# A change to a kernel

A Trainium2 kernel in raw Bass. Each change is traced through the code before it is run; then its result is given, and at the end why.

## The inputs

From the reference program:

~~~python
kernel_name = 'mk_gps_d2_gnn_r32_1842f0'
~~~

The reference program's inputs, by name, type and shape:

~~~text
x: float32 [625, 1024]
src: int32 [10625]
dst: int32 [10625]
edge_weight: float32 [10625]
L0_gnn_W: float32 [1024, 1024]
L0_mix_gamma1: float32 [1024]
L0_mix_beta1: float32 [1024]
L0_mix_wq: float32 [1024, 16, 64]
L0_mix_wk: float32 [1024, 16, 64]
L0_mix_wv: float32 [1024, 16, 64]
L0_mix_wo: float32 [16, 64, 1024]
L0_mix_w1: float32 [1024, 128]
L0_mix_b1: float32 [128]
L0_mix_w2: float32 [128, 1024]
L0_mix_b2: float32 [1024]
L0_ffn_gate_w: float32 [1024, 8]
L0_ffn_gate_up_w: float32 [8, 1024, 128]
L0_ffn_down_w: float32 [8, 64, 1024]
L1_gnn_rms_w: float32 [1024]
L1_gnn_W_down: float32 [1024, 256]
L1_gnn_Wl: float32 [256, 256]
L1_gnn_Wr: float32 [256, 256]
L1_gnn_att: float32 [4, 64]
L1_gnn_W_up: float32 [256, 1024]
L1_mix_Wq: float32 [1024, 1024]
L1_mix_Wk: float32 [1024, 1024]
L1_mix_Wv: float32 [1024, 1024]
L1_mix_Wo: float32 [1024, 1024]
L1_mix_bo: float32 [1024]
L1_mix_proj: float32 [266, 64]
L1_ffn_gate_w: float32 [16, 1024]
L1_ffn_We1: float32 [16, 511, 1024]
L1_ffn_be1: float32 [16, 511]
L1_ffn_We3: float32 [16, 511, 1024]
L1_ffn_be3: float32 [16, 511]
L1_ffn_We2: float32 [16, 1023, 512]
L1_ffn_be2: float32 [16, 1023]
L1_ffn_Ws1: float32 [1023, 1024]
L1_ffn_bs1: float32 [1023]
L1_ffn_Ws3: float32 [1023, 1024]
L1_ffn_bs3: float32 [1023]
L1_ffn_Ws2: float32 [1023, 1024]
L1_ffn_bs2: float32 [1023]
~~~

## The kernel

This version passes the check below. Parts that the changes do not touch are left out, as marked.

~~~python
from contextlib import ExitStack
import concourse.bass as bass
from concourse import mybir
F32 = mybir.dt.float32
BF16 = mybir.dt.bfloat16
F32R = mybir.dt.float32r
F16 = mybir.dt.float16
I32 = mybir.dt.int32
ACT = mybir.ActivationFunctionType
ALU = mybir.AluOpType
AX = mybir.AxisListType
P = 128
N = 625
T = 5
R = N // T
D = 1024
K = D // P
HALF = 512
HEADS, DH = 16, 64
EB = 85
EDGES = EB * R
M = 266
# ... lines 23 to 26 left out
SLOTS_W = 6
BLK = 128
NBLK = (2 * N + NE1 * (BLK - 1)) // BLK
PAIRS = (NBLK + 1) // 2
AHEAD = 2 * PAIRS + 2
TOKEN_PIECES = ((0, 313), (313, 312))
class Steps:
    def __init__(self, sem):
        self.sem, self.n = sem, 0
    def mark(self, ins, by=1):
        ins.then_inc(self.sem, by)
        self.n += by
        return self.n
# ... lines 40 to 51 left out
class Ring:
    def __init__(self, banks, filled, emptied):
        self.banks, self.filled, self.emptied = banks, filled, emptied
        self.made = self.taken = 0
    def produce(self, pe):
        if self.made >= len(self.banks):
            pe.wait_ge(self.emptied, self.made - len(self.banks) + 1)
        self.made += 1
        return self.banks[(self.made - 1) % len(self.banks)]
    def consume(self, eng):
        self.taken += 1
        eng.wait_ge(self.filled, self.taken)
        return self.banks[(self.taken - 1) % len(self.banks)]
    def wait_empty(self, eng):
        if self.made:
            eng.wait_ge(self.emptied, self.made)
class Weights:
    def __init__(self, ring, loaded):
        self.ring, self.loaded = ring, loaded
        self.sources, self.slot_of, self.issued, self.taken, self.freed = [], [], 0, 0, []
    def loads(self, slot, n):
        return self.slot_of[:n].count(slot)
    def issue(self, sp, until=None):
        while self.issued < (len(self.sources) if until is None else until):
            n, src = self.issued, self.sources[self.issued]
            slot = self.slot_of[n]
            if self.loads(slot, n):
                last = max(m for m in range(n) if self.slot_of[m] == slot)
                if last >= len(self.freed):
                    break
                sp.wait_ge(*self.freed[last])
            sp.dma_start(self.ring[:, slot, 0:src.shape[1]], src).then_inc(self.loaded[slot], 16)
            self.issued += 1
    def free(self, sem, value):
        self.freed.append((sem, value))
    def take(self, pe):
        slot = self.slot_of[self.taken]
        pe.wait_ge(self.loaded[slot], 16 * (self.loads(slot, self.taken) + 1))
        self.taken += 1
        return self.ring[:, slot, :]
def tok(t):
    return slice(t * R, (t + 1) * R)
def gps_kernel(nc, a, out):
    ctx = ExitStack()
    with ctx:
        def sem(name):
            return ctx.enter_context(nc.semaphore(name))
        def sb(name, shape, dt=F32, scope=ctx):
            return scope.enter_context(nc.sbuf_tensor(name, shape, dt))
        def dram(name, shape, dt=F32):
# ... lines 102 to 108 stand in the diff
        xn3_d = dram("xn3_d", (N, D))
        token_d = dram("token_d", (AHEAD * BLK, 1), I32)
        routed_d = dram("routed_d", (2 * PAIRS * BLK, D))
        wring = sb("wring", [P, SLOTS_W, 4096])
        ident = sb("ident", [P, P])
        ones = sb("ones", [P, P])
        res = sb("res", [R, T, D])
# ... lines 116 to 120 left out
        gb = sb("gb", [P, 3, K])
        proj = sb("proj", [P, M])
        banks = [ctx.enter_context(nc.psum_tensor(f"bank{i}", [P, HALF], F32)) for i in range(8)]
        d_filled, d_emptied = sem("d_filled"), sem("d_emptied")
        s_filled, s_emptied = sem("s_filled"), sem("s_emptied")
        dring = Ring(banks[0:4], d_filled, d_emptied)
        sring = Ring(banks[4:8], s_filled, s_emptied)
        wt = Weights(wring, [sem(f"weights_in_{i}") for i in range(SLOTS_W)])
        consts_in = sem("consts_in")
        consts_made = sem("consts_made")
        dve_step = Steps(sem("dve_step"))
        pool_step = Steps(sem("pool_step"))
        ln_var, ln_root = sem("ln_var"), sem("ln_root")
# ... lines 134 to 140 stand in the diff
            + [a["L0_wo"][i] for i in range(2)] + [a["L0_mlp"]]
            + [a["L0_gate_up"][i] for i in range(2)] + [a["L0_down"]]
            + [a["L1_gnn_in"]]
            + [a["L1_Wq"][i] for i in range(2)] + [a["L1_Wk"][i] for i in range(2)]
            + [a["L1_Wv"][i] for i in range(2)] + [a["L1_Wo"][i] for i in range(2)]
            + [a["L1_W_up"]]
# ... lines 147 to 153 stand in the diff
            eng.wait_ge(steps.sem, steps.n)
        def dve_norm_scale(v, eps, rms=False):
            if rms:
                dve_step.mark(v.tensor_tensor(var_eps[:], mv[:, :, 0], mv[:, :, 0], ALU.mult))
                after(v, dve_step)
# ... lines 159 to 167 left out
        def dve_half_stats(v, src, t, h):
            dve_step.mark(v.bn_stats(stats[:, t, h, :], src[:, t, h * HALF:(h + 1) * HALF]))
        def dve_row_stats(v, src, halves_done=False):
# ... lines 171 to 178 left out
        def dve_add_to_res(v):
            for t, cols, bank in rows_tiles(v):
                v.tensor_tensor(res[:, t, cols], bank, res[:, t, cols], ALU.add).then_inc(d_emptied, 1)
                v.wait_ge(d_emptied, dring.taken)
                dve_half_stats(v, res, t, cols.start // HALF)
        def dve_layer_norm(v, src, dst, eps, halves_done=False):
            dve_row_stats(v, src, halves_done)
            dve_norm_scale(v, eps)
            for t in range(T):
                normed.mark(v.tensor_scalar(dst[:, t, :], src[:, t, :], mv[:, t, 0:1], rstd[:, t:t + 1],
                                            ALU.subtract, ALU.mult))
        act_calls = [0]
        def act_ln_root(s):
            act_calls[0] += 1
            s.wait_ge(ln_var, act_calls[0])
            s.activation(root[:], var_eps[:], ACT.Sqrt).then_inc(ln_root, 1)
        def pe_transposes(pe, src, chunks=K):
# ... lines 196 to 208 left out
        def evac_transposes(eng, ring, parity, dst, put, chunks=K, scaled=False):
# ... lines 210 to 222 left out
        def pe_wait_evacuated(pe):
            dring.wait_empty(pe)
            sring.wait_empty(pe)
        def pe_gemm_rows(pe, act_t, halves=2, chunks=K, beside=None):
# ... lines 227 to 238 left out
        def pe_gemm_cols(pe, act_t, halves=2, chunks=K, ring=dring):
# ... lines 240 to 249 left out
        def pe_gemm_slot(pe, act_t, chunks):
            w = wt.take(pe)
            for h in range(2):
                for t in range(T):
# ... lines 254 to 258 left out
                    ins.then_inc(d_filled, 1)
            wt.free(dring.filled, dring.made)
        def rows_tiles(v, halves=2):
            for h in range(halves):
                for t in range(T):
                    yield t, slice(h * HALF, (h + 1) * HALF), dring.consume(v)[0:R, :]
        def cols_tiles(eng, halves=2, ring=dring):
            for m in range(4 * halves):
                for at, n in TOKEN_PIECES:
                    yield m, slice(at, at + n), ring.consume(eng)[:, 0:n]
# ... lines 269 to 314 stand in the diff
                pe.wait_ge(normed.sem, T)
                pe_transposes(pe, res)
                pe_wait_evacuated(pe)
# ... lines 318 to 460 stand in the diff
                        ins = pe.matmul(bank[:, 0:PAIR], kp[:, t, p * P:(p + 1) * P],
                                        vplus[:, t, 2 * p:2 * p + 2, :].rearrange("r h d -> r (h d)"),
                                        start=(t == 0), stop=(t == T - 1))
                    ins.then_inc(d_filled, 1)
                pe_wait_evacuated(pe)
                for t in range(T):
                    for p0, n in GROUPS:
                        bank = dring.produce(pe)
                        for p in range(p0, p0 + n):
                            ins = pe.matmul(bank[0:R, (p - p0) * PAIR:(p - p0 + 1) * PAIR], q_t[:, p, tok(t)],
                                            kvs[:, p, :], start=True, stop=True)
                        ins.then_inc(d_filled, 1)
                pe_wait_evacuated(pe)
# ... lines 474 to 490 stand in the diff
                    v.tensor_copy(kvs[DH:P, p, DH + 1:PAIR], bank[DH:P, DH + 1:PAIR]).then_inc(d_emptied, 1)
                for t in range(T):
                    for p0, n in GROUPS:
                        bank = dring.consume(v)[0:R, 0:n * PAIR].rearrange("r (h d) -> r h d", d=DH + 1)
# ... lines 495 to 497 left out
                        v.tensor_tensor(kp[:, t, hs.start * DH:hs.stop * DH].rearrange("r (h d) -> r h d", d=DH),
                                        bank[:, :, 0:DH], den[:, hs].unsqueeze(2).to_broadcast([R, 2 * n, DH]),
                                        ALU.mult).then_inc(d_emptied, 1)
                evac_transposes(v, dring, 0, ln1_t, lambda o, i, k: v.tensor_copy(o, i))
# ... lines 502 to 521 stand in the diff
                w = wt.take(pe)
                for at, n in TOKEN_PIECES:
                    bank = sring.produce(pe)
                    for k in range(K):
# ... lines 526 to 563 stand in the diff
                s.wait_ge(bias_in, 32)
                evac_transposes(s, sring, 1, q_t, lambda o, i, k: s.activation(
                    o, i, ACT.Identity, scale=gb[:, 0, k:k + 1], bias=gb[:, 1, k:k + 1]), scaled=True)
                for at, n in TOKEN_PIECES:
                    bank = sring.consume(s)
# ... lines 569 to 584 stand in the diff
        x_t = sb("x_t", [P, K, N], scope=s5)
        rows = sb("rows", [R, T, D], scope=s5)
        gate8 = sb("gate8", [P, K * NE0], scope=s5)
        gu = sb("gu", [R, T, 2 * NE0 * FF0], scope=s5)
# ... lines 589 to 592 left out
        silu_done = Steps(sem("silu_done"))
        def pe_logits(pe, act_t, gate, ne):
# ... lines 595 to 599 left out
            ins.then_inc(d_filled, 1)
        def dve_top2(v, r, ne, call):
            def step(ins):
                dve_step.mark(ins)
                after(v, dve_step)
# ... lines 605 to 608 left out
            v.tensor_tensor(r.p[:], bank, per_row(r.top[:, 0, :]), ALU.subtract).then_inc(d_emptied, 1)
            v.wait_ge(d_emptied, dring.taken)
            v.sem_inc(router_sem[0], 1)
# ... lines 612 to 637 left out
            def _(pool):
                pool_rank(pool, router, NE0)
# ... lines 640 to 679 left out
            def _(s):
                act_ln_root(s)
                evac_transposes(s, sring, 1, x_t, lambda o, i, k: s.activation(o, i, ACT.Copy))
                act_router(s, router, 1)
                s.wait_ge(d_emptied, gu_tiles[0])
                for t in range(T):
                    silu_done.mark(s.activation(sg[:, t, :].rearrange("r (e c) -> r e c", c=FF0),
                                                gu[:, t, :].rearrange("r (e c) -> r e c", c=2 * FF0)[:, :, 0:FF0],
                                                ACT.Silu))
                evac_transposes(s, sring, 1, x_t, lambda o, i, k: s.activation(o, i, ACT.Copy), chunks=4)
            @block.sync
            def _(sp):
                sp.dma_start(gate8[:], a["gate8"]).then_inc(consts_in, 16)
                wt.issue(sp)
# ... lines 694 to 704 left out
        with nc.Block() as block:
            @block.tensor
            def _(pe):
# ... lines 708 to 721 left out
                for t in range(T):
# ... lines 723 to 728 left out
                    ins.then_inc(d_filled, 1)
                wt.free(dring.filled, dring.made)
            @block.vector
            def _(v):
                dve_layer_norm(v, res, rows1, 1e-5, halves_done=True)
                evac_transposes(v, dring, 0, x1_t, lambda o, i, k: v.tensor_copy(o, i))
                v.wait_ge(d_emptied, turned_tiles[0])
                v.wait_ge(s_emptied, turned_tiles[1])
                for k in range(0, K, 2):
                    v.tensor_scalar(g_t[:, k, :], x1_t[:, k, :], gb[:, 2, k:k + 1], None, ALU.mult).then_inc(g_made, 1)
# ... lines 739 to 741 left out
                for m in range(2):
                    for at, n in TOKEN_PIECES:
                        bank = dring.consume(v)
                        v.tensor_copy(down_t[:, m, at:at + n], bank[:, 0:n]).then_inc(d_emptied, 1)
                for t in range(T):
                    v.tensor_scalar(xlr[:, t, :], dring.consume(v)[0:R, :], rstd[:, t:t + 1], None, ALU.mult)\
                        .then_inc(d_emptied, 1)
            @block.scalar
            def _(s):
                act_ln_root(s)
                evac_transposes(s, sring, 1, x1_t, lambda o, i, k: s.activation(o, i, ACT.Copy))
                s.wait_ge(d_emptied, turned_tiles[0])
                s.wait_ge(s_emptied, turned_tiles[1])
                for k in range(1, K, 2):
                    s.activation(g_t[:, k, :], x1_t[:, k, :], ACT.Copy, scale=gb[:, 2, k:k + 1]).then_inc(g_made, 1)
                act_ln_root(s)
            @block.sync
            def _(sp):
                dring.wait_empty(sp)
# ... lines 761 to 768 stand in the diff
        gat_buf = wring[:, 3:6, :].rearrange("p s c -> p (s c)")
        gat_at = [0]
        def carve(floats, rows=R):
            gat_at[0] += floats
# ... lines 773 to 792 left out
        gat_step, gat_consts = Steps(sem("gat_step")), sem("gat_consts")
# ... lines 794 to 796 left out
        def gather_group(pool, g):
            if g >= 2:
                pool.wait_ge(group_used, g - 1)
            for j in range(GB):
                b = g * GB + j
                for table, index, to in ((xl_d, src1_i, gl), (xr_d, dst1_i, gr)):
                    if g < GROUPS_E:
                        pool.indirect_dma_start(
                            out=to[:, g % 2, j, :], out_offset=None, in_=table,
                            in_offset=bass.IndirectOffsetOnAxis(ap=index[:, b:b + 1], axis=0))\
# ... lines 807 to 867 left out
        with nc.Block() as block:
# ... lines 869 to 883 left out
            def _(pe):
# ... lines 885 to 896 left out
                for side in range(2):
                    bank = dring.produce(pe)
                    for k in range(K):
                        pe.wait_ge(squared.sem, side * K + k + 1)
                        at = HEADS - 2 - 2 * k
                        for t in range(T):
                            ins = pe.matmul(bank[0:R, t * SEL:(t + 1) * SEL], sq[:, k % 2, tok(t)],
                                            pair_sel[:, at:at + SEL], start=(k == 0 and t == 0), stop=(k == K - 1),
                                            skip_group_check=True)
# ... lines 906 to 960 left out
            def _(sp):
                sp.dma_start(src1_i, a["src"]).then_inc(gat_in, 16)
                sp.dma_start(dst1_i, a["dst"]).then_inc(gat_in, 16)
                sp.dma_start(att_b, a["att"].to_broadcast([R, HID])).then_inc(gat_in, 16)
                wt.issue(sp)
# ... lines 966 to 969 left out
        MC = 89
# ... lines 971 to 1153 left out
            def _(sp):
                sp.wait_ge(hsem["q_used"], UNITS)
                sp.dma_start(bo, a["L1_bo"].to_broadcast([R, D]).rearrange("r (a c) -> r a c", a=2)).then_inc(bias_in, 16)
                wt.issue(sp)
# ... lines 1158 to 1236 left out
            def _(s):
                s.wait_ge(seg_step, EBL * (GH + 1) + 2)
                act_out.mark(s.activation(logit, logit, ACT.Exp))
                for b in range(EBL):
                    s.wait_ge(msg_made.sem, b + 1)
                    if b >= 3:
                        s.wait_ge(msg_used.sem, b - 2)
                    msg_rounded.mark(s.activation(msg_hi[:, b % 3, :], msg[:, b % 3, :], ACT.Copy))
# ... lines 1245 to 1270 left out
            def _(sp):
                wt.issue(sp, until=FFN_LOADS)
# ... lines 1273 to 1291 left out
        before = sb("before", [R, T + 1, NE1], scope=s12)
# ... lines 1293 to 1355 left out
                def step(ins):
                    dve_step.mark(ins)
                    after(v, dve_step)
# ... lines 1359 to 1510 left out
        with nc.Block() as block:
# ... lines 1512 to 1597 left out
            def _(s):
# ... lines 1599 to 1604 left out
                def routed(j, i, p, first):
                    s.wait_ge(biases_in[p], 32 * i + 32)
                    s.wait_ge(g_filled, j + 1)
                    for c in range(4):
                        ins = s.activation(gate_t[:, p, c, :], bank_g[:, c * BLK:(c + 1) * BLK], ACT.Silu,
                                           bias=b13[:, p, c:c + 1])
# ... lines 1611 to 1620 left out
            def _(pool):
                def gather(j, s, index):
                    pool.indirect_dma_start(out=picked[:, s, :], out_offset=None, in_=xn3_d,
                                            in_offset=bass.IndirectOffsetOnAxis(ap=index, axis=0))\
# ... lines 1625 to 1637 left out
                pairs = pair_loop(pool, routed)
# ... lines 1639 to 1667 left out
        with nc.Block() as block:
            @block.gpsimd
            def _(pool):
                for t in range(T):
                    for n in range(2):
                        pool.indirect_dma_start(out=picks[:, n, t, :], out_offset=None, in_=routed_d,
                                                in_offset=bass.IndirectOffsetOnAxis(ap=slot_i[:, n, t:t + 1], axis=0))\
                            .then_inc(picks_in[t], 16)
            @block.vector
            def _(v):
                def step(ins):
                    dve_step.mark(ins)
                    after(v, dve_step)
# ... lines 1681 to 1760 left out
            def _(sp):
                for t in range(T):
                    sp.wait_ge(joined.sem, joined.n - T + t + 1)
                    sp.dma_start(out[tok(t), :], res[:, t, :]).then_inc(out_in, 16)
                sp.wait_ge(out_in, 16 * T)
# ... lines 1766 to 1773 left out
def arrays_of(x, src, dst, edge_weight, **w):
    import numpy as np
    w = {k: np.asarray(v) for k, v in w.items()}
    z = np.zeros
    f = np.float32
    r = {}
# ... lines 1780 to 1786 stand in the diff
    r["L0_mlp"] = np.concatenate([_chunked(w["L0_mix_w1"]), w["L0_mix_w2"]], 1)
    r["gb"] = np.stack([_columns(w["L0_mix_gamma1"]), _columns(w["L0_mix_beta1"]), _columns(w["L1_gnn_rms_w"])], 1)
    r["gate8"] = _chunked(w["L0_ffn_gate_w"])
    r["gate16"] = _chunked(w["L1_ffn_gate_w"].T)
# ... lines 1791 to 1828 left out
~~~

## The check

Each version is built for the chip and then run in the instruction-level simulator with its race detector on. The run must end, and the outputs must be finite and agree with the reference within bounds. A version can fail by a data race, a semaphore race, a deadlock, NaN or inf, wrong values, a read of memory that it has not written, or a refusal by the build. The simulator fills memory that was never written with NaN and refuses most reads of bytes that still belong to an earlier tile. The race detector takes semaphore waits and drains, with what follows from them, as order. Queue order serves between TensorE's matmuls and transposes, except in the row-tile case below; on another engine it does not order a compute instruction's write after an earlier compute instruction's read, whatever the distance. It also counts as data races, when nothing orders them, two engines on one PSUM bank and 32-partition quadrant, reads included; two matmuls from different row tiles of one tiling mode into one bank and quadrant; and two Pool instructions in which different Q7 cores both read or both write the same 16 partitions, the cores being counted from each operand's start partition. A wait on an engine's compute instruction covers its earlier compute instructions. Most reads of SBUF or PSUM bytes last written under another tensor's name are refused, padding included.

## Change 1, to the kernel above

~~~diff
--- before.py
+++ after.py
@@ -102,7 +102,10 @@
             return nc.dram_tensor(name, shape, dt, kind="Internal").ap()
         def scope():
             return ctx.enter_context(ExitStack())
-        agg_d = dram("agg_d", (N, D))
+        TABLE_ROWS = P * 3072
+        tables_d = [dram(f"table{i}_d", (TABLE_ROWS, 2)) for i in range(2)]
+        pairs_d = dram("pairs_d", (N, 2 * N))
+        pid_d = dram("pid_d", (1, EDGES))
         xl_d = dram("xl_d", (N, HID))
         xr_d = dram("xr_d", (N, HID))
         segmax_d = dram("segmax_d", (N, GH))
@@ -134,7 +137,7 @@
         normed = Steps(sem("normed"))
         dve_out = Steps(sem("dve_out"))
         act_out = Steps(sem("act_out"))
-        edges_in, bias_in, scratch_out = sem("edges_in"), sem("bias_in"), sem("scratch_out")
+        bias_in, scratch_out = sem("bias_in"), sem("scratch_out")
         wt.sources = (
             [a["L0_W"][i] for i in range(2)] + [a["L0_wq"][i] for i in range(2)]
             + [a["L0_wk"][i] for i in range(2)] + [a["L0_wv"][i] for i in range(2)]
@@ -147,7 +150,7 @@
             + [a["L1_Ws1"][i] for i in range(2)] + [a["L1_Ws3"][i] for i in range(2)]
             + [a["L1_Ws2"][i] for i in range(2)])
         MIX_LOADS, FFN_LOADS = 15, 27
-        wt.slot_of = ([n % SLOTS_W for n in range(MIX_LOADS)] + [n % 3 for n in range(MIX_LOADS, FFN_LOADS)]
+        wt.slot_of = ([0, 1, 2, 3, 0, 1, 2, 3, 2, 3, 0, 2, 3, 4, 5] + [n % 3 for n in range(MIX_LOADS, FFN_LOADS)]
                       + [3, 4, 5])
         ln_calls = [0]
         def after(eng, steps):
@@ -269,46 +272,59 @@
         l0 = scope()
         ln1_buf = sb("ln1_buf", [P, T * D], scope=l0)
         ln1_t = ln1_buf[:, 0:K * N].rearrange("p (k n) -> p k n", n=N)
-        l0_gnn = scope()
-        support = sb("support", [R, T, D], scope=l0_gnn)
-        src_i = sb("src_i", [R, EB], I32, scope=l0_gnn)
-        dst_i = sb("dst_i", [R, EB], I32, scope=l0_gnn)
-        edge_w = sb("edge_w", [R, EB], scope=l0_gnn)
+        CH_B = 5
+        CHUNKS, CHUNK = EB // CH_B, CH_B * R
+        eq_buf = sb("eq_buf", [P, 2 * CHUNK], scope=l0)
+        eq, eq_part = eq_buf[0:R, 0:CHUNK], eq_buf[0:R, CHUNK:]
+        zeros = eq_buf[:, 0:HALF]
+        upper = wring[:, 4:6, :].rearrange("p s c -> p (s c)")
+        upper_at = [0]
+        def above(floats, rows=R):
+            upper_at[0] += floats
+            return upper[0:rows, upper_at[0] - floats:upper_at[0]]
+        support = above(T * D).rearrange("r (t d) -> r t d", d=D)
+        rows_b = above(4 * CHUNK, P).rearrange("p (s k c) -> p s k c", s=2, k=2)
+        lower_tri = above(R, P)
+        pid = above(EB)
+        pid_move = above(EB)
+        edge_sums = above(2 * EB).rearrange("r (b k) -> r b k", k=2)
+        edge_at = above(EB).bitcast(I32)
+        spare_row = above(1, P)
+        spare_f = above(1)
+        seen = above(CH_B)
+        sel = above(CH_B)
+        assert upper_at[0] <= 2 * 4096
+        kvs = rows_b.rearrange("p s k c -> p (s k c)")[:, 0:K * 2 * (DH + 1)].rearrange("p (k d) -> p k d", k=K)
+        lower = wring[:, 0:2, :].rearrange("p s c -> p (s c)")
+        pairs = lower[0:R, 0:8 * N].rearrange("r (s k c) -> r s k c", s=2, k=2)
+        adj_t = lower[0:R, 8 * N:13 * N].rearrange("r (s n) -> r s n", n=N)
         x_in = [sem(f"x_in_{t}") for t in range(T)]
+        ints_in, ids_made, ids_out = sem("ints_in"), Steps(sem("ids_made")), sem("ids_out")
+        tables_clear, rows_in = sem("tables_clear"), [sem("rows_in_0"), sem("rows_in_1")]
+        chunk_made, dd = sem("chunk_made"), Steps(sem("dd"))
+        added = [sem("added_0"), sem("added_1")]
+        pairs_in = [sem("pairs_in_0"), sem("pairs_in_1")]
+        pairs_summed, pairs_out, adj_turned = sem("pairs_summed"), sem("pairs_out"), sem("adj_turned")
+        adj_read = sem("adj_read")
+        mix_set = sem("mix_set")
+        zeros_set, spare_set = sem("zeros_set"), sem("spare_set")
         s1 = scope()
         xn_t = sb("xn_t", [P, K, N], scope=s1)
         ln1 = sb("ln1", [R, T, D], scope=s1)
+        ints = sb("ints", [P, 4 * P], I32, scope=s1)
+        floats = sb("floats", [P, 4 * P], scope=s1)
+        s1.close()
+        s3 = scope()
+        q_t = sb("q_t", [P, K, N], scope=s3)
+        kp = sb("kp", [R, T, D], scope=s3)
+        vplus = sb("vplus", [R, T, HEADS, DH + 1], scope=s3)
+        s3b = scope()
+        den = sb("den", [R, HEADS], scope=s3b)
+        STAB = 0.001
+        PAIR = 2 * (DH + 1)
+        GROUPS = ((0, 3), (3, 3), (6, 2))
+        marks = {}
         with nc.Block() as block:
-            @block.gpsimd
-            def _(pool):
-                pool_step.mark(pool.memset(ones[:], 1.0))
-                pool_step.mark(pool.memset(ident[:], 0.0))
-                after(pool, pool_step)
-                pool.affine_select(out=ident[:], in_=ident[:], compare_op=ALU.not_equal, fill=1.0, base=0,
-                                   pattern=[[-1, P]], channel_multiplier=1).then_inc(consts_made, 1)
-            @block.vector
-            def _(v):
-                for t in range(T):
-                    v.wait_ge(x_in[t], 16)
-                    for h in range(2):
-                        dve_half_stats(v, support, t, h)
-                dve_layer_norm(v, support, res, 1e-5, halves_done=True)
-                evac_transposes(v, dring, 0, xn_t, lambda o, i, k: v.tensor_copy(o, i))
-                after(v, normed)
-                dve_layer_norm(v, res, ln1, 1e-6)
-                v.wait_ge(consts_in, 32)
-                for t, cols, bank in rows_tiles(v):
-                    v.tensor_copy(support[:, t, cols], bank).then_inc(d_emptied, 1)
-                evac_transposes(v, dring, 0, ln1_t, lambda o, i, k: v.tensor_scalar(
-                    o, i, gb[:, 0, k:k + 1], gb[:, 1, k:k + 1], ALU.mult, ALU.add), scaled=True)
-            @block.scalar
-            def _(s):
-                act_ln_root(s)
-                evac_transposes(s, sring, 1, xn_t, lambda o, i, k: s.activation(o, i, ACT.Copy))
-                act_ln_root(s)
-                s.wait_ge(consts_in, 32)
-                evac_transposes(s, sring, 1, ln1_t, lambda o, i, k: s.activation(
-                    o, i, ACT.Identity, scale=gb[:, 0, k:k + 1], bias=gb[:, 1, k:k + 1]), scaled=True)
             @block.tensor
             def _(pe):
                 pe.wait_ge(consts_made, 1)
@@ -318,143 +334,24 @@
                 pe_gemm_rows(pe, xn_t)
                 pe.wait_ge(normed.sem, 2 * T)
                 pe_transposes(pe, ln1)
-            @block.sync
-            def _(sp):
-                for t in range(T):
-                    sp.dma_start(support[:, t, :], a["x"][tok(t), :]).then_inc(x_in[t], 16)
-                sp.dma_start(gb[:], a["gb"]).then_inc(consts_in, 16)
-                sp.dma_start(proj[:], a["proj"]).then_inc(consts_in, 16)
-                sp.dma_start(src_i[:], a["src"]).then_inc(edges_in, 16)
-                sp.dma_start(dst_i[:], a["dst"]).then_inc(edges_in, 16)
-                sp.dma_start(edge_w[:], a["edge_w"]).then_inc(edges_in, 16)
-                wt.issue(sp)
-        s1.close()
-        NC = N + 1
-        s2 = scope()
-        hot_src = sb("hot_src", [R, 2, NC], F32R, scope=s2)
-        hot_dst = sb("hot_dst", [R, 2, 2, NC], F32R, scope=s2)
-        node_i = sb("node_i", [R, NC], I32, scope=s2)
-        node_h = sb("node_h", [R, NC], F16, scope=s2)
-        src_f = sb("src_f", [R, EB], scope=s2)
-        dst_f = sb("dst_f", [R, EB], scope=s2)
-        part_r = sb("part_r", [R, 2, EB], F32R, scope=s2)
-        part_f = part_r[:].bitcast(F32)
-        hots_made, hots_used = sem("hots_made"), sem("hots_used")
-        adj_summed, adj_copied = sem("adj_summed"), Steps(sem("adj_copied"))
-        pieces = []
-        for t in range(T):
-            at = t * NC
-            while at < (t + 1) * NC:
-                n = min((t + 1) * NC, (at // HALF + 1) * HALF) - at
-                pieces.append((t, at - t * NC, n, at // HALF, at % HALF))
-                at += n
-        LOOPED = (EB - 2) // 4
-        with nc.Block() as block:
-            @block.gpsimd
-            def _(pool):
-                pool.iota(node_i[:], [[1, NC]], base=0, channel_multiplier=0).then_inc(consts_made, 1)
-            def edge_hots(v, b, s):
-                v.tensor_scalar(hot_src[:, s, :], node_h[:], src_f[:, b], None, ALU.is_equal).then_inc(hots_made, 1)
-                for part in range(2):
-                    v.tensor_scalar(hot_dst[:, s, part, :], node_h[:], dst_f[:, b], part_f[:, part, b],
-                                    ALU.is_equal, ALU.mult).then_inc(hots_made, 1)
-            @block.vector
-            def _(v):
-                v.wait_ge(edges_in, 48)
-                v.wait_ge(consts_made, 2)
-                dve_step.mark(v.tensor_copy(node_h[:], node_i[:]))
-                dve_step.mark(v.tensor_copy(src_f[:], src_i[:]))
-                dve_step.mark(v.tensor_copy(dst_f[:], dst_i[:]))
-                dve_step.mark(v.tensor_copy(part_r[:, 0, :], edge_w[:]))
-                after(v, dve_step)
-                dve_step.mark(v.tensor_tensor(part_r[:, 1, :], edge_w[:], part_f[:, 0, :], ALU.subtract))
-                after(v, dve_step)
-                edge_hots(v, slice(0, 1), 0)
-                edge_hots(v, slice(1, 2), 1)
-                with v.Fori(0, LOOPED) as i:
-                    for c in range(4):
-                        v.wait_ge(hots_used, 4 * i + (c + 1))
-                        edge_hots(v, bass.ds(4 * i + (c + 2), 1), c % 2)
-                for b in range(4 * LOOPED + 2, EB):
-                    v.wait_ge(hots_used, b - 1)
-                    edge_hots(v, slice(b, b + 1), b % 2)
-            @block.tensor
-            def _(pe):
                 pe_wait_evacuated(pe)
-                def block_sums(s, first=False, last=False):
-                    opened = set()
-                    for t, col, cols, bank, at in pieces:
-                        for part in range(2):
-                            ins = pe.matmul(banks[bank][0:R, at:at + cols], hot_src[:, s, tok(t)],
-                                            hot_dst[:, s, part, col:col + cols],
-                                            start=first and bank not in opened,
-                                            stop=last and part == 1, skip_group_check=True)
-                            opened.add(bank)
-                    return ins
-                pe.wait_ge(hots_made, 3)
-                block_sums(0, first=True).then_inc(hots_used, 1)
-                with pe.Fori(0, LOOPED) as i:
-                    for c in range(4):
-                        pe.wait_ge(hots_made, 12 * i + 3 * (c + 2))
-                        block_sums((c + 1) % 2).then_inc(hots_used, 1)
-                for b in range(4 * LOOPED + 1, EB):
-                    pe.wait_ge(hots_made, 3 * (b + 1))
-                    block_sums(b % 2, last=(b == EB - 1)).then_inc((hots_used, adj_summed)[b == EB - 1], 1)
-        s2.close()
-        s2b = scope()
-        adj = sb("adj", [R, T, N], scope=s2b)
-        agg = sb("agg", [R, T, D], scope=s2b)
-        with nc.Block() as block:
-            @block.vector
-            def _(v):
-                for n, (t, col, cols, bank, at) in enumerate(pieces):
-                    if n == 0:
-                        v.wait_ge(adj_summed, 1)
-                    cols = min(cols, N - col)
-                    adj_copied.mark(v.tensor_copy(adj[:, t, col:col + cols], banks[bank][0:R, at:at + cols]))
-                for t, cols, bank in rows_tiles(v):
-                    v.tensor_copy(agg[:, t, cols], bank).then_inc(d_emptied, 1)
-            @block.tensor
-            def _(pe):
-                after(pe, adj_copied)
-                for h in range(2):
-                    for t in range(T):
-                        bank = dring.produce(pe)
-                        for s in range(T):
-                            ins = pe.matmul(bank[0:R, :], adj[:, s, tok(t)], support[:, s, h * HALF:(h + 1) * HALF],
-                                            start=(s == 0), stop=(s == T - 1))
-                        ins.then_inc(d_filled, 1)
-            @block.sync
-            def _(sp):
-                for t in range(T):
-                    sp.wait_ge(d_emptied, dring.made - T + t + 1)
-                    sp.dma_start(agg_d[tok(t), :], agg[:, t, :]).then_inc(scratch_out, 16)
-                sp.wait_ge(scratch_out, 16 * T)
-        s2b.close()
-        l0_gnn.close()
-        s3 = scope()
-        q_t = sb("q_t", [P, K, N], scope=s3)
-        kp = sb("kp", [R, T, D], scope=s3)
-        vplus = sb("vplus", [R, T, HEADS, DH + 1], scope=s3)
-        s3b = scope()
-        kvs = sb("kvs", [P, K, 2 * (DH + 1)], scope=s3b)
-        den = sb("den", [R, HEADS], scope=s3b)
-        STAB = 0.001
-        PAIR = 2 * (DH + 1)
-        GROUPS = ((0, 3), (3, 3), (6, 2))
-        with nc.Block() as block:
-            @block.gpsimd
-            def _(pool):
-                pool_step.mark(pool.memset(kvs[:], 0.0))
-                pool_step.mark(pool.memset(vplus[:, :, :, DH:DH + 1], 1.0))
-            @block.tensor
-            def _(pe):
-                pe_wait_evacuated(pe)
+                marks["s1_read"] = (dring.made, sring.made)
                 pe_gemm_cols(pe, ln1_t)
                 pe_gemm_rows(pe, ln1_t)
+                marks["keys_done"] = wt.freed[5]
                 pe_gemm_rows(pe, ln1_t)
+                for t in range(T):
+                    pe.wait_ge(pairs_summed, t + 1)
+                    weights = pairs[:, t % 2, 0, :].rearrange("r (n k) -> r n k", k=2)[:, :, 0]
+                    for s0, n in ((0, 4), (4, 1)):
+                        bank = dring.produce(pe)
+                        for j in range(n):
+                            ins = pe.transpose(bank[0:R, tok(j)], weights[:, tok(s0 + j)], ident[0:R, 0:R])
+                        ins.then_inc(d_filled, 1)
+                    pe.wait_ge(d_filled, dring.made)
+                    pe.sem_inc(adj_turned, 1)
                 pe_wait_evacuated(pe)
-                pe.wait_ge(pool_step.sem, pool_step.n)
+                pe.wait_ge(mix_set, 2)
                 for p in range(K):
                     bank = dring.produce(pe)
                     for t in range(T):
@@ -474,17 +371,121 @@
                 pe_transposes(pe, kp)
                 pe_wait_evacuated(pe)
                 pe_gemm_rows(pe, ln1_t)
+            @block.gpsimd
+            def _(pool):
+                pool.memset(zeros, 0.0).then_inc(zeros_set, 1)
+                pool_step.mark(pool.memset(ones[:], 1.0))
+                pool_step.mark(pool.memset(ident[:], 0.0))
+                pool_step.mark(pool.memset(lower_tri, 0.0))
+                after(pool, pool_step)
+                pool.affine_select(out=ident[:], in_=ident[:], compare_op=ALU.not_equal, fill=1.0, base=0,
+                                   pattern=[[-1, P]], channel_multiplier=1).then_inc(consts_made, 1)
+                pool.affine_select(out=lower_tri, in_=lower_tri, compare_op=ALU.is_ge, fill=1.0, base=0,
+                                   pattern=[[1, R]], channel_multiplier=-1).then_inc(spare_set, 1)
+                pool.iota(spare_row.bitcast(I32), [[1, 1]], base=N * N, channel_multiplier=1).then_inc(spare_set, 1)
+                pool.wait_ge(tables_clear, 32)
+                for b in range(EB):
+                    if b % CH_B == 0:
+                        pool.wait_ge(chunk_made, b // CH_B + 1)
+                    if b >= 2:
+                        pool.wait_ge(added[b % 2], 16 * (b // 2))
+                    pool.indirect_dma_start(
+                        out=tables_d[b % 2], out_offset=bass.IndirectOffsetOnAxis(ap=edge_at[:, b:b + 1], axis=0),
+                        in_=edge_sums[:, b, :], in_offset=None, compute_op=ALU.add).then_inc(added[b % 2], 16)
+                def load_pairs(t):
+                    for k in range(2):
+                        pool.dma_start(pairs[:, t % 2, k, :],
+                                       tables_d[k][0:N * N, :].rearrange("(d s) k -> d (s k)", s=N)[tok(t), :])\
+                            .then_inc(pairs_in[t % 2], 16)
+                pool.wait_ge(d_filled, marks["s1_read"][0] + 1)
+                pool.memset(vplus[:, :, :, DH:DH + 1], 1.0).then_inc(mix_set, 1)
+                pool.wait_ge(added[0], 16 * ((EB + 1) // 2))
+                pool.wait_ge(added[1], 16 * (EB // 2))
+                pool.memset(kvs, 0.0).then_inc(mix_set, 1)
+                pool.wait_ge(*marks["keys_done"])
+                load_pairs(0)
+                load_pairs(1)
+                for t in range(T):
+                    pool.wait_ge(pairs_in[t % 2], 32 * (t // 2 + 1))
+                    pool.tensor_tensor(pairs[:, t % 2, 0, :], pairs[:, t % 2, 0, :], pairs[:, t % 2, 1, :],
+                                       ALU.add).then_inc(pairs_summed, 1)
+                    pool.wait_ge(pairs_summed, t + 1)
+                    pool.dma_start(pairs_d[tok(t), :], pairs[:, t % 2, 0, :]).then_inc(pairs_out, 16)
+                    if t + 2 < T:
+                        pool.wait_ge(pairs_out, 16 * (t + 1))
+                        pool.wait_ge(adj_turned, t + 1)
+                        load_pairs(t + 2)
+            def dve_ids(v):
+                def step(ins):
+                    ids_made.mark(ins)
+                    after(v, ids_made)
+                v.wait_ge(ints_in, 64)
+                v.wait_ge(spare_set, 2)
+                step(v.tensor_copy(floats[:], ints[:]))
+                v.tensor_copy(spare_f, spare_row[0:R, :].bitcast(I32)).then_inc(ids_made.sem, 1)
+                ids_made.n += 1
+                step(v.scalar_tensor_tensor(out=floats[0:EB, 0:R], in0=floats[0:EB, P:P + R], scalar=float(N),
+                                            in1=floats[0:EB, 0:R], op0=ALU.mult, op1=ALU.add))
+                step(v.scalar_tensor_tensor(out=pid, in0=floats[0:R, 3 * P:3 * P + EB], scalar=float(N),
+                                            in1=floats[0:R, 2 * P:2 * P + EB], op0=ALU.mult, op1=ALU.add))
+                step(v.tensor_scalar(pid_move, pid, spare_f, None, ALU.subtract))
+            def dve_chunk(v, c):
+                bs = slice(c * CH_B, (c + 1) * CH_B)
+                by_block = "r (b e) -> r b e"
+                if c == 0:
+                    v.wait_ge(tables_clear, 32)
+                v.wait_ge(rows_in[c % 2], 32 * (c // 2 + 1))
+                dd.mark(v.tensor_tensor(eq.rearrange(by_block, e=R), rows_b[0:R, c % 2, 0, :].rearrange(by_block, e=R),
+                                        pid[:, bs].unsqueeze(2).to_broadcast([R, CH_B, R]), ALU.is_equal))
+                after(v, dd)
+                dd.mark(v.tensor_tensor(eq_part, eq, rows_b[0:R, c % 2, 1, :], ALU.mult))
+                dd.mark(v.tensor_reduce(edge_sums[:, bs, 1], eq.rearrange(by_block, e=R), AX.X, ALU.add))
+                after(v, dd)
+                dd.mark(v.tensor_reduce(edge_sums[:, bs, 0], eq_part.rearrange(by_block, e=R), AX.X, ALU.add))
+                after(v, dd)
+                dd.mark(v.tensor_tensor(eq_part.rearrange(by_block, e=R), eq.rearrange(by_block, e=R),
+                                        lower_tri[0:R, :].unsqueeze(1).to_broadcast([R, CH_B, R]), ALU.mult))
+                after(v, dd)
+                dd.mark(v.tensor_reduce(seen, eq_part.rearrange(by_block, e=R), AX.X, ALU.add))
+                after(v, dd)
+                dd.mark(v.scalar_tensor_tensor(out=sel, in0=seen, scalar=0.0, in1=pid_move[:, bs],
+                                               op0=ALU.is_equal, op1=ALU.mult))
+                after(v, dd)
+                dd.mark(v.tensor_scalar(sel, sel, spare_f, None, ALU.add))
+                after(v, dd)
+                v.tensor_copy(edge_at[:, bs], sel).then_inc(chunk_made, 1)
             @block.vector
             def _(v):
-                for m, cols, bank in cols_tiles(v):
+                dve_ids(v)
+                for t in range(T):
+                    v.wait_ge(x_in[t], 16)
+                    for h in range(2):
+                        dve_half_stats(v, support, t, h)
+                dve_layer_norm(v, support, res, 1e-5, halves_done=True)
+                evac_transposes(v, dring, 0, xn_t, lambda o, i, k: v.tensor_copy(o, i))
+                after(v, normed)
+                dve_layer_norm(v, res, ln1, 1e-6)
+                v.wait_ge(consts_in, 32)
+                for n, (t, cols, bank) in enumerate(rows_tiles(v)):
+                    v.tensor_copy(support[:, t, cols], bank).then_inc(d_emptied, 1)
+                    dve_chunk(v, n)
+                evac_transposes(v, dring, 0, ln1_t, lambda o, i, k: v.tensor_scalar(
+                    o, i, gb[:, 0, k:k + 1], gb[:, 1, k:k + 1], ALU.mult, ALU.add), scaled=True)
+                for n, (m, cols, bank) in enumerate(cols_tiles(v)):
                     v.tensor_scalar(q_t[:, m, cols], bank, 0.0, STAB, ALU.max, ALU.add).then_inc(d_emptied, 1)
+                    if n % 2 and 2 * T + n // 2 < CHUNKS:
+                        dve_chunk(v, 2 * T + n // 2)
                 for t, cols, bank in rows_tiles(v):
                     v.tensor_scalar(kp[:, t, cols], bank, 0.0, STAB, ALU.max, ALU.add).then_inc(d_emptied, 1)
-                v.wait_ge(pool_step.sem, pool_step.n)
+                v.wait_ge(mix_set, 2)
                 for t, cols, bank in rows_tiles(v):
                     h0 = cols.start // DH
                     v.tensor_copy(vplus[:, t, h0:h0 + HALF // DH, 0:DH],
                                   bank.rearrange("r (h d) -> r h d", d=DH)).then_inc(d_emptied, 1)
+                for t in range(T):
+                    v.tensor_copy(adj_t[:, 0:4, tok(t)], dring.consume(v)[0:R, 0:4 * R].rearrange("r (s n) -> r s n", n=R))\
+                        .then_inc(d_emptied, 1)
+                    v.tensor_copy(adj_t[:, 4, tok(t)], dring.consume(v)[0:R, 0:R]).then_inc(d_emptied, 1)
                 for p in range(K):
                     bank = dring.consume(v)
                     v.tensor_copy(kvs[0:DH, p, 0:DH + 1], bank[0:DH, 0:DH + 1])
@@ -502,20 +503,73 @@
                 dve_add_to_res(v)
             @block.scalar
             def _(s):
+                def load_rows(c):
+                    for k, row in enumerate((pid_d, a["edge_w"])):
+                        s.dma_start(rows_b[:, c % 2, k, :], row[:, c * CHUNK:(c + 1) * CHUNK].to_broadcast([P, CHUNK]))\
+                            .then_inc(rows_in[c % 2], 16)
+                def next_rows(chunks):
+                    for c in chunks:
+                        s.wait_ge(chunk_made, c - 1)
+                        load_rows(c)
+                s.dma_start(ints[0:EB, 0:R], a["src_rows"]).then_inc(ints_in, 16)
+                s.dma_start(ints[0:EB, P:P + R], a["dst_rows"]).then_inc(ints_in, 16)
+                s.dma_start(ints[0:R, 2 * P:2 * P + EB], a["src"]).then_inc(ints_in, 16)
+                s.dma_start(ints[0:R, 3 * P:3 * P + EB], a["dst"]).then_inc(ints_in, 16)
+                s.wait_ge(ids_made.sem, 3)
+                s.dma_start(pid_d.rearrange("o (b e) -> (o b) e", e=R), floats[0:EB, 0:R]).then_inc(ids_out, 16)
+                s.wait_ge(ids_out, 16)
+                load_rows(0)
+                load_rows(1)
+                act_ln_root(s)
+                evac_transposes(s, sring, 1, xn_t, lambda o, i, k: s.activation(o, i, ACT.Copy))
+                act_ln_root(s)
+                s.wait_ge(consts_in, 32)
+                next_rows(range(2, 2 * T + 1))
+                evac_transposes(s, sring, 1, ln1_t, lambda o, i, k: s.activation(
+                    o, i, ACT.Identity, scale=gb[:, 0, k:k + 1], bias=gb[:, 1, k:k + 1]), scaled=True)
+                next_rows(range(2 * T + 1, CHUNKS))
                 evac_transposes(s, sring, 1, ln1_t, lambda o, i, k: s.activation(o, i, ACT.Copy))
             @block.sync
             def _(sp):
-                wt.issue(sp)
+                for t in range(T):
+                    sp.dma_start(support[:, t, :], a["x"][tok(t), :]).then_inc(x_in[t], 16)
+                sp.dma_start(gb[:], a["gb"]).then_inc(consts_in, 16)
+                sp.dma_start(proj[:], a["proj"]).then_inc(consts_in, 16)
+                wt.issue(sp, until=1)
+                sp.wait_ge(zeros_set, 1)
+                for table in tables_d:
+                    sp.dma_start(table.rearrange("(p n c) k -> p n (c k)", p=P, c=HALF // 2),
+                                 zeros.unsqueeze(1).to_broadcast([P, 2 * 3072 // HALF, HALF])).then_inc(tables_clear, 16)
+                wt.issue(sp, until=10)
+                sp.wait_ge(pairs_out, 16 * T)
+                sp.wait_ge(adj_turned, T)
+                wt.issue(sp, until=13)
         s3b.close()
         bcast = sb("bcast", [R, D], scope=s3)
-        mid_t = sb("mid_t", [P, N], scope=s3)
+        mid_t = eq_buf[:, 0:N]
         b1_col = sb("b1_col", [P, 1], scope=s3)
         mlp_out, mlp_tiles = Steps(sem("mlp_out")), []
-        x_again = vplus[:].rearrange("r t h d -> r (t h d)")[:, 0:T * D].rearrange("r (t d) -> r t d", d=D)
-        agg_again = ln1_buf[0:R, :].rearrange("r (t d) -> r t d", d=D)
+        x_added = [sem(f"x_added_{t}") for t in range(T)]
+        agg_order = [(n // T, n % T) for n in range(2 * T)]
+        EARLY_AGG, MID_AGG = 3, 2
+        tile_order = [("agg", n) for n in range(EARLY_AGG, EARLY_AGG + MID_AGG)]
+        for n in range(2 * T):
+            tile_order.append(("mlp", n))
+            if n % 2 == 0:
+                tile_order.append(("agg", EARLY_AGG + MID_AGG + n // 2))
+        assert [n for kind, n in tile_order if kind == "agg"] == list(range(EARLY_AGG, 2 * T))
         with nc.Block() as block:
             @block.tensor
             def _(pe):
+                def agg_tile(n):
+                    h, t = agg_order[n]
+                    bank = dring.produce(pe)
+                    for s in range(T):
+                        ins = pe.matmul(bank[0:R, :], adj_t[:, s, tok(t)], support[:, s, h * HALF:(h + 1) * HALF],
+                                        start=(s == 0), stop=(s == T - 1))
+                    ins.then_inc(d_filled, 1)
+                for n in range(EARLY_AGG):
+                    agg_tile(n)
                 pe.wait_ge(normed.sem, normed.n + T)
                 pe_transposes(pe, kp)
                 pe_wait_evacuated(pe)
@@ -526,38 +580,50 @@
                         ins = pe.matmul(bank[:, 0:n], w[:, k * P:(k + 1) * P], q_t[:, k, at:at + n],
                                         start=(k == 0), stop=(k == K - 1))
                     ins.then_inc(s_filled, 1)
-                pe_wait_evacuated(pe)
-                for h in range(2):
-                    for t in range(T):
-                        bank = dring.produce(pe)
-                        pe.matmul(bank[0:R, :], mid_t[:, tok(t)], w[:, D + h * HALF:D + (h + 1) * HALF],
-                                  start=True, stop=True).then_inc(d_filled, 1)
+                for kind, n in tile_order:
+                    if kind == "agg":
+                        agg_tile(n)
+                        continue
+                    if n == 0:
+                        sring.wait_empty(pe)
+                    h, t = n // T, n % T
+                    bank = dring.produce(pe)
+                    pe.matmul(bank[0:R, :], mid_t[:, tok(t)], w[:, D + h * HALF:D + (h + 1) * HALF],
+                              start=True, stop=True).then_inc(d_filled, 1)
                 wt.free(dring.filled, dring.made)
             @block.vector
             def _(v):
                 dve_layer_norm(v, res, kp, 1e-6, halves_done=True)
+                def add_agg(n):
+                    h, t = agg_order[n]
+                    half = slice(h * HALF, (h + 1) * HALF)
+                    bank = dring.consume(v)[0:R, :]
+                    v.wait_ge(x_added[t], 16)
+                    dve_step.mark(v.tensor_tensor(res[:, t, half], bank, res[:, t, half], ALU.add))
+                    after(v, dve_step)
+                    v.sem_inc(d_emptied, 1)
+                for n in range(EARLY_AGG):
+                    add_agg(n)
                 v.wait_ge(bias_in, 32)
                 evac_transposes(v, dring, 0, q_t, lambda o, i, k: v.tensor_scalar(
                     o, i, gb[:, 0, k:k + 1], gb[:, 1, k:k + 1], ALU.mult, ALU.add), scaled=True)
-                v.wait_ge(edges_in, 80)
-                for t in range(T):
-                    dve_step.mark(v.tensor_tensor(res[:, t, :], res[:, t, :], x_again[:, t, :], ALU.add))
-                after(v, dve_step)
-                for t in range(T):
-                    dve_step.mark(v.tensor_tensor(res[:, t, :], res[:, t, :], agg_again[:, t, :], ALU.add))
                 def add_output(n):
                     half = slice(n // T * HALF, (n // T + 1) * HALF)
                     v.wait_ge(mlp_out.sem, n + 1)
                     dve_step.mark(v.tensor_tensor(res[:, n % T, half], res[:, n % T, half], kp[:, n % T, half], ALU.add))
                     after(v, dve_step)
                     dve_half_stats(v, res, n % T, n // T)
-                mlp_tiles.append(dring.taken)
-                for n, (t, cols, bank) in enumerate(rows_tiles(v)):
-                    v.tensor_tensor(kp[:, t, cols], bank, bcast[:, cols], ALU.add).then_inc(d_emptied, 1)
-                    if n >= 2:
-                        add_output(n - 2)
-                for n in range(2 * T - 2, 2 * T):
-                    add_output(n)
+                for kind, n in tile_order:
+                    if kind == "agg":
+                        add_agg(n)
+                        continue
+                    half = slice(n // T * HALF, (n // T + 1) * HALF)
+                    bank = dring.consume(v)[0:R, :]
+                    v.tensor_tensor(kp[:, n % T, half], bank, bcast[:, half], ALU.add).then_inc(d_emptied, 1)
+                    mlp_tiles.append(dring.taken)
+                    if n >= 1:
+                        add_output(n - 1)
+                add_output(2 * T - 1)
             @block.scalar
             def _(s):
                 act_ln_root(s)
@@ -569,16 +635,20 @@
                     s.activation(mid_t[:, at:at + n], bank[:, 0:n], ACT.Gelu, bias=b1_col[:, 0:1])\
                         .then_inc(s_emptied, 1)
                 for n in range(2 * T):
-                    s.wait_ge(d_emptied, mlp_tiles[0] + n + 1)
+                    s.wait_ge(d_emptied, mlp_tiles[n])
                     half = slice(n // T * HALF, (n // T + 1) * HALF)
                     mlp_out.mark(s.activation(kp[:, n % T, half], kp[:, n % T, half], ACT.Gelu))
             @block.sync
             def _(sp):
                 sp.dma_start(b1_col[:], a["L0_b1"]).then_inc(bias_in, 16)
                 sp.dma_start(bcast[:], a["L0_b2"].to_broadcast([R, D])).then_inc(bias_in, 16)
-                sp.dma_start(x_again, a["x"].rearrange("(t p) d -> p t d", p=R)).then_inc(edges_in, 16)
-                sp.dma_start(agg_again, agg_d.rearrange("(t p) d -> p t d", p=R)).then_inc(edges_in, 16)
+                sp.wait_ge(d_filled, mlp_tiles[-1])
                 wt.issue(sp)
+            @block.gpsimd
+            def _(pool):
+                for t in range(T):
+                    pool.wait_ge(normed.sem, normed.n - T + t + 1)
+                    pool.dma_start(res[:, t, :], a["x"][tok(t), :], accum_op=ALU.add).then_inc(x_added[t], 16)
         s3.close()
         l0.close()
         s5 = scope()
@@ -761,8 +831,9 @@
                 sp.dma_start(xl_d.rearrange("(t p) d -> p t d", p=R), xlr[:, :, 0:HID]).then_inc(scratch_out, 16)
                 sp.dma_start(xr_d.rearrange("(t p) d -> p t d", p=R), xlr[:, :, HID:]).then_inc(scratch_out, 16)
                 wt.issue(sp)
-                sp.wait_ge(scratch_out, 16 * (T + 2))
+                sp.wait_ge(scratch_out, 32)
         s6.close()
+        NC = N + 1
         EBL = EB + T
         GB = 5
         GROUPS_E = EB // GB
@@ -1780,7 +1851,8 @@
     r["x"] = np.asarray(x)
     r["src"] = np.asarray(src).reshape(R, EB)
     r["dst"] = np.asarray(dst).reshape(R, EB)
-    r["edge_w"] = np.asarray(edge_weight).reshape(R, EB)
+    r["src_rows"], r["dst_rows"] = r["src"].T, r["dst"].T
+    r["edge_w"] = np.asarray(edge_weight).reshape(R, EB).T.reshape(1, EDGES)
     r["L0_W"] = _slot_rows(w["L0_gnn_W"], K)
     for n in ("wq", "wk", "wv", "wo"):
         r[f"L0_{n}"] = _slot_rows(w[f"L0_mix_{n}"].reshape(D, D), K)
~~~

### Trace

1. Hunks in order.
 - DRAM: `agg_d` goes; `tables_d` (2 × 393216 rows of 2), `pairs_d`, `pid_d` come.
 - `edges_in` goes; `wt.slot_of` for loads 0..14 becomes 0,1,2,3,0,1,2,3,2,3,0,2,3,4,5.
 - Layout: `eq_buf` in SBUF; `support`, `rows_b`, `lower_tri`, ids and `kvs` in `wring` slots 4-5; `pairs`, `adj_t` in slots 0-1. `s1` closes before the block, so `q_t`, `kp`, `vplus` overlay `xn_t`, `ln1`, `ints`/`floats`.
 - The first block merges several old ones: ids, 17 chunks, 85 accumulating scatters, pair loads, transposes into `adj_t`.
 - Mix block: aggregation tiles interleave with MLP tiles; Pool accumulates x into `res`; `mid_t` sits in `eq_buf`.
 - `scratch_out` wait becomes 32; `NC` moves; inputs `src_rows`, `dst_rows` and a reordered `edge_w`.

2. Does the carving fit? Above: 5120+2500+125+85+85+170+85+1+1+5+5 = 8182 ≤ 8192. Lower: 5000+3125 = 8125 ≤ 8192. `kvs` is 8×130 = 1040 of 2500 floats.

3. SBUF peak, mix block, in bytes: `wring` 98304, `ident`+`ones` 1024, `res` 20480, `gb` 96, `proj` 1064, `ln1_buf` 20480, `eq_buf` 5000, `q_t` 20000, `kp` 20480, `vplus` 20800, `bcast` 4096, `b1_col` 4: 211828. The statistics tensors are declared in left-out lines; if they are `stats`, `mv`, `rstd`, `var_eps`, `root`, they add about 340. The Trainium skill's SBUF page gives about 208 KiB usable, 212992. Roughly 800 bytes remain, enough for small padding; tight, not over.

4. Weight slots. Load 4 waits `freed[0]`, load 8 (slot 2) waits `freed[6]`, load 10 (slot 0) follows `pairs_out` 80 and `adj_turned` 5. Its width is 2048, so it stays in slot 0 and spares `adj_t` in slot 1. Loads 13 and 14 enter slots 4 and 5, first uses with no freed wait; `sp.wait_ge(d_filled, mlp_tiles[-1])` protects them. The last order entries are mlp 8, agg 9, mlp 9, so every `support` and `adj_t` read precedes that count. Load 16 (slot 1) follows the same wait; load 17 needs `freed[11]`, absent, so `issue` breaks. The PE function is traced first, so `freed` and `marks` exist when the others use them.

5. Overlays. Does `q_t` land on live `xn_t`? DVE writes it after a tile of the GEMM that follows the reads of `xn_t`. `kp` follows the transposes of `ln1` likewise. For `vplus` over `floats`, Pool waits for `d_filled` at `s1_read + 1`; PE got there through `pe_wait_evacuated`, ACT evacuated only after `s.wait_ge(ids_out, 16)`, and DVE had finished its ids. Ordered, and no old name is read after the new one writes.

6. `floats[:]` copied from `ints[:]` covers [128, 512], while the DMAs fill [85,125] twice and [125,85] twice. Is that a read of unwritten bytes that counts? Nothing earlier owned the bytes, so no earlier-tile refusal follows from the printed code. The NaN fill read as int32 is an ordinary integer and converts to a finite float. Later reads take `[0:EB, 0:R]`, `[0:EB, P:P+R]` and `[0:R, 2P..2P+85]`, `[0:R, 3P..]`, all loaded. The garbage goes nowhere; a stricter unwritten-read rule would be a residual risk.

7. Id values: dst·625 + src ≤ 390624, exact in fp32. Counts of `ids_made`: copy 1, `spare_f` 2, row ids 3, so ACT's wait at 3 is right. `lower_tri` keeps 0 where e − r ≥ 0 and fills 1 where e < r. `sel` gives pid for the first of equal pairs, otherwise 390625 + r. Indices are therefore unique in one scatter, which the Trainium skill's DMA page requires, and the largest is 390749 < 393216.

8. Chunks. Slot c%2 of `rows_b`: load c waits `chunk_made` c−1, so chunk c−2 is done. c=0: `rows_in[0]` 32; c=9: `rows_in[1]` 160; c=16: `rows_in[0]` 288. Chunks 0..9 run in `rows_tiles`, 10..16 at odd n of 16 column tiles. ACT loads 2..10 before evacuating `ln1`; c=10 waits 9, supplied by DVE without ACT's evacuation of `ln1`. No cycle. Does the next chunk overwrite `sel` while `tensor_copy(edge_at…)` reads it? DVE waits on later `dd` marks first, and those cover the copy. `eq` and `eq_part` rewrites each follow an `after(v, dd)`. `zeros` is overwritten only after `tables_clear` 32.

9. Scatters: b=2 waits `added[0]` 16, b=84 waits `added[0]` 672; per table one is in flight, so no accumulate is lost and the semaphore has a single pending source. Pool's wait at 17 chunks precedes `memset(kvs)`, so `rows_b` is free. Both final `added` waits (43 and 42 scatters) precede `load_pairs`, and `keys_done` frees slots 0-1.

10. Pairs: t=0 sums at `pairs_in[0]` 32, t=4 at 96. Reload t+2 waits `pairs_out` 16(t+1), `adj_turned` t+1 and the sum, so all readers are done. Transposes fill 500 then 125 columns, matching two `consume` calls per t. `weights` is [dst, src]; transposed it is `adj_t[src, s, dst]`, and the product with `support` sums over src. Correct orientation. `pairs_d` is never read, which harms nothing. PE waits on `pairs_summed` only after the value GEMM, whose tiles DVE drains once `mix_set` reaches 2; Pool reaches 2 without waiting on those tiles.

11. Mix block. Pool's accumulate into `res[:, t, :]` waits for the DVE normalisation of that t; `add_agg` waits `x_added[t]`. Accumulate from GpSimd is legal by the DMA page. Three early tiles fit four banks. At mlp n DVE runs `add_output(n-1)`: output 5 comes after agg 5, output 8 at mlp 9 after agg 8, output 9 after agg 9, so half statistics see complete rows. ACT waits `mlp_tiles[n]`, the count after that tile, so GELU follows the bias add. `v.sem_inc(d_emptied, 1)` follows `after`, so it cannot overtake an earlier tile. `mid_t` reads follow `sring.wait_empty`.

12. Tail: the five removed `scratch_out` increments leave 2 × 16 = 32, matching the wait. Later uses of `consts_made` or `scratch_out` would be in left-out lines and are not guessed at.

13. Weighing: no fault found. The riskiest access is the overlay of `vplus` on `floats`, closed by `pool.wait_ge(d_filled, marks["s1_read"][0] + 1)` with ACT's `ids_out` wait behind it. The partial fill of `ints` and the narrow SBUF margin remain as doubts. The forecast is a pass.

Verdict before the run: it passes the check (chance of passing: 69 in 100).

### Result

The version read memory that it had not written, or went out of bounds.

~~~text
RuntimeError: Attempt to read data for sbuf tensor ints (id: 21) accessed memory that's partially uninitialized
~~~

## Trying a fix

The message reports a read of the SBUF tensor `ints` that touches bytes never written. `step(v.tensor_copy(floats[:], ints[:]))`, added by the change, reads all 128 rows and 512 columns. The four DMAs behind `ints_in` fill only [85, 125] at columns 0 and 128 and [125, 85] at columns 256 and 384. Rows 125 to 127, the column gaps and rows 85 to 124 of the first two blocks stay unwritten. Step 6 saw this access, but judged it harmless because later reads avoid the garbage; the copy itself is the refused read. A repair must convert only loaded bytes. Two strided copies do this without a memset that the DMAs would have to wait for. They add one `ids_made` count, so the wait guarding the `pid_d` store must become 4.

~~~diff
--- before.py
+++ after.py
@@ -422,5 +422,7 @@
                 v.wait_ge(ints_in, 64)
                 v.wait_ge(spare_set, 2)
-                step(v.tensor_copy(floats[:], ints[:]))
+                for rows, at, n in ((EB, 0, R), (R, 2 * P, EB)):
+                    step(v.tensor_copy(floats[0:rows, at:at + 2 * P].rearrange("r (k c) -> r k c", c=P)[:, :, 0:n],
+                                       ints[0:rows, at:at + 2 * P].rearrange("r (k c) -> r k c", c=P)[:, :, 0:n]))
                 v.tensor_copy(spare_f, spare_row[0:R, :].bitcast(I32)).then_inc(ids_made.sem, 1)
                 ids_made.n += 1
@@ -516,5 +518,5 @@
                 s.dma_start(ints[0:R, 2 * P:2 * P + EB], a["src"]).then_inc(ints_in, 16)
                 s.dma_start(ints[0:R, 3 * P:3 * P + EB], a["dst"]).then_inc(ints_in, 16)
-                s.wait_ge(ids_made.sem, 3)
+                s.wait_ge(ids_made.sem, 4)
                 s.dma_start(pid_d.rearrange("o (b e) -> (o b) e", e=R), floats[0:EB, 0:R]).then_inc(ids_out, 16)
                 s.wait_ge(ids_out, 16)
~~~

Each copy now reads exactly the two blocks that its DMAs filled, and the later readers of `floats` use only those blocks. The counts run copy 1, copy 2, `spare_f` 3, row ids 4, so the store to `pid_d` still follows the row ids. The new risk is that count, which checks out. A second fault may have been hidden, since the run stopped early: the narrow SBUF margin evidently built, but the scatters and the mix block are untested. A pass is more likely than not. Chance of passing: 69 in 100.

The patched version passed the check.

The run confirms that the two block copies and the count of 4 satisfy the check together; neither was tested alone, and nothing was run on a chip. The patch cures the fault and gives up no part of the change. One word of the cause is too strong: "A repair must convert only loaded bytes". Writing all of `ints` before the four loads, with a wait between, would also make the whole copy legal.

## Why change 1 failed

The rule comes from the check's text, which fails a version for reading memory that it has not written, whether or not the value is used. `v.wait_ge(ints_in, 64)` orders the four loads but writes none of the rest. Before the change, `src_i`, `dst_i` and `edge_w` were separate [R, EB] tensors, each filled whole by its own DMA, so whole-tensor copies were legal.

On a chip the code shows no harm: the stray elements are converted lane by lane, and every later read of `floats` takes only loaded rectangles.

The trace in hindsight. Step 6 stood on the failing line. It quoted the copy of `floats[:]` from `ints[:]`, listed the four smaller loads, and asked whether such a read counts. It then closed the question by tracing where the garbage goes, and called a stricter rule "a residual risk". The assumption left unchecked was that an unused unwritten element is harmless to the check.

The point that NaN read as int32 becomes a finite number answers only the clause on NaN. The point that no earlier tile owned the bytes answers only the clause on stale bytes. The clause on unwritten memory stands apart from both, and setting `[128, 512]` beside `[85, 125]` and `[125, 85]` was enough to apply it.

Step 13 then listed the partial fill as a doubt and ranked the `vplus` overlay as riskier. The carving sums of 8182 and 8125, the 211828 bytes and the `ids_made` count recount correctly. The trace named no second fault, and the run of the patched version showed none.

To carry over. When several DMAs fill parts of one tile and a later instruction reads the whole tile, compare the rectangles written with the operand read. Under this check an unwritten element that a `tensor_copy` reads fails at the read, even if its value is never used.
